# A change to a kernel

A Trainium2 kernel in Tile. Each change is traced through the code before it is run; then its result is given, and at the end why.

## The inputs

From the reference program:

~~~python
kernel_name = 'mk_gnn_preln_d2_gnn_r8_d3d61d'
~~~

The reference program's inputs, by name, type and shape:

~~~text
x: float32 [1250, 1024]
src: int32 [20000]
dst: int32 [20000]
edge_weight: float32 [20000]
L0_gnn_wenc: float32 [500, 1024]
L0_gnn_benc: float32 [500]
L0_gnn_wdec: float32 [1024, 500]
L0_gnn_bdec: float32 [1024]
L0_gnn_conv_weight: float32 [500, 500]
L0_gnn_lin_weight: float32 [500, 500]
L1_gnn_W: float32 [1024, 1024]
L1_gnn_b: float32 [1024]
~~~

## The kernel

This version passes the check below. Parts that the changes do not touch are left out, as marked.

~~~python
from contextlib import ExitStack
import concourse.bass as bass
import concourse.tile as tile
from concourse import mybir
from concourse.masks import make_identity
from concourse._compat import with_exitstack
F32 = mybir.dt.float32
FR = mybir.dt.float32r
F16 = mybir.dt.float16
BF16 = mybir.dt.bfloat16
I32 = mybir.dt.int32
AF = mybir.ActivationFunctionType
OP = mybir.AluOpType
AX = mybir.AxisListType
P = 128
# ... lines 16 to 22 stand in the diff
    tc: tile.TileContext,
    x: bass.AP,
    src: bass.AP,
    dst: bass.AP,
    edge_weight: bass.AP,
    wencT: bass.AP,
    benc: bass.AP,
    wdecT: bass.AP,
    bdec: bass.AP,
    conv: bass.AP,
    linT: bass.AP,
    w1T: bass.AP,
    b1: bass.AP,
    out: bass.AP,
):
    nc = tc.nc
    N, D = x.shape
    E = src.shape[0]
    EMB = conv.shape[0]
    T = 125
    NT = N // T
    KD = D // P
    EC = EMB // T
    CH = 2 * T
    NCH = N // CH
    HALF = D // 2
    GS = 5
    NG = N // GS
    NB = NG // T
    GRAN = 8
    WIN = P
    NW = (E - WIN) // GRAN + 1
    NS = E // GRAN
    PB = 5
    APARTS = ((0, 4), (4, 4), (8, 2))
# ... lines 58 to 71 stand in the diff
            i = self.free.pop(0)
            t = mem.tile(shape, dtype, tag=f"{self.tag}{i}", name=name)
            self.of[name] = i
            return t
# ... lines 76 to 138 stand in the diff
            nc.vector.bn_stats(st[:, i, :], xt[:, i * HALF : (i + 1) * HALF])
        nc.vector.bn_aggr(mv, st)
    def scale_of(mv, rs):
        ve = small.tile([T, 1], F32, name="ve")
        nc.vector.tensor_scalar_add(ve, mv[:, 1:2], EPS)
        nc.gpsimd.tensor_tensor(rs[:, 0:1], ve, half_neg[:T, 0:1], op=OP.pow)
        nc.vector.scalar_tensor_tensor(
            rs[:, 1:2], mv[:, 0:1], -1.0, rs[:, 0:1], op0=OP.mult, op1=OP.mult
        )
    def transposed(hn, hT, lT, at):
        for q in range(2):
            p = ps_t.tile([P, 4, T], F32, tag="pt", name="pt")
            for k in range(4):
                kk = 4 * q + k
                nc.tensor.transpose(p[:, k, :], hn[:, kk * P : (kk + 1) * P], ident[:T, :T])
# ... lines 154 to 161 stand in the diff
                    start=(part == 0 and n == 0), stop=(part == 2 and n == len(terms) - 1),
                )
    edges = {}
    def edge_starts():
        smp = const.tile([T, NS // T], F32, name="smp")
        nc.vector.tensor_copy(smp, dsb[:, :, 0])
        ps = [ps_t.tile([P, 4, T], F32, tag="pt", name=f"pstart{b}") for b in range(NB)]
        nj = NS // T // 2
        for h in range(2):
            cmp = big.tile([T, nj, NG], BF16, f"cmp{h}")
            for j in range(nj):
                jj = h * nj + j
                nc.vector.tensor_scalar(
                    cmp[:, j, :], thr[:T], smp[:, jj : jj + 1], None, op0=OP.is_gt
                )
            for b in range(NB):
                for j in range(nj):
                    nc.tensor.matmul(
                        ps[b][:T, 0, 0:1], cmp[:, j, b * T : (b + 1) * T], ones_b[:T],
                        start=(h == 0 and j == 0), stop=(h == 1 and j == nj - 1),
                    )
            big.give(f"cmp{h}")
        sf = const.tile([T, NB], F32, name="sf")
        row = const.tile([T, NB], I32, name="row")
        for b in range(NB):
            nc.vector.tensor_scalar(
                sf[:, b : b + 1], ps[b][:T, 0, 0:1], -1.0, 0.0, op0=OP.add, op1=OP.max
            )
        nc.vector.tensor_scalar(row, sf, float(NW - 1), None, op0=OP.min)
        edges["row"] = row
    def edge_gather():
        row = edges["row"]
        ed = big.tile([T, NB, 3, WIN], F32, "ed")
        for b in range(NB):
            nc.gpsimd.indirect_dma_start(
                out=ed[:, b].rearrange("p f e -> p (f e)"), out_offset=None,
                in_=win.rearrange("r f e -> r (f e)"),
                in_offset=bass.IndirectOffsetOnAxis(ap=row[:, b : b + 1], axis=0),
            )
        wk = big.tile([T, 7, NB, WIN], F32, "wk")
        sf, df, dd, m, a, key, r = (wk[:, i] for i in range(7))
        f5 = mid.tile([T, NB, 5, WIN], BF16, "f5")
        nc.vector.tensor_copy(sf, ed[:, :, 0, :].bitcast(I32))
        nc.vector.tensor_copy(df, ed[:, :, 1, :].bitcast(I32))
        nc.vector.tensor_tensor(
            dd, df, base_f.unsqueeze(2).to_broadcast([T, NB, WIN]), op=OP.subtract
        )
        nc.vector.tensor_scalar(m, dd, 0.0, None, op0=OP.is_ge)
        hit = const.tile([T, 1], F32, name="hit")
        nc.vector.scalar_tensor_tensor(
# ... lines 212 to 218 stand in the diff
        nc.vector.scalar_tensor_tensor(f5[:, :, 0, :], a, -float(T), sf, op0=OP.mult, op1=OP.add)
        nc.vector.scalar_tensor_tensor(key, a, float(GS), dd, op0=OP.mult, op1=OP.add)
        nc.vector.scalar_tensor_tensor(key, key, 1.0, m, op0=OP.add, op1=OP.mult)
        nc.vector.tensor_scalar(f5[:, :, 1, :], key, -1.0, None, op0=OP.add)
        w = ed[:, :, 2, :]
        nc.vector.tensor_copy(f5[:, :, 2, :], w)
        nc.vector.tensor_sub(r, w, f5[:, :, 2, :])
# ... lines 226 to 233 stand in the diff
                nc.tensor.transpose(p[:, f, :T], f5[:, b, f, :], ident_b[:T, :T])
            gs = slice(b * T, (b + 1) * T)
            nc.vector.tensor_copy(eb[:, gs], p[:, 0, :T].unsqueeze(2).to_broadcast([P, T, 2]))
            nc.vector.tensor_copy(ek[:, gs], p[:, 1, :T].unsqueeze(2).to_broadcast([P, T, 2]))
            for q in range(3):
# ... lines 239 to 265 stand in the diff
        )
        nc.vector.tensor_tensor(
            pairs(mv[:, :, 1:4, :]),
# ... lines 269 to 274 stand in the diff
            nc.tensor.matmul(
                p[:, g, :], left, mv[:, g, 0:2, :].rearrange("p q m -> p (q m)"),
                start=True, stop=False,
# ... lines 278 to 295 stand in the diff
        )
# ... lines 297 to 343 stand in the diff
        n = rows - (extra is not None)
        shape = view.shape[1:]
        size = 1
        for s in shape:
            size *= s
# ... lines 349 to 355 stand in the diff
        nc.gpsimd.tensor_sub(w[:, 1, :size], f[:, :size], w[:, 0, :size])
        mid.give(f"{name}f")
        return w
    def load_square(ap, name):
        v = ap.rearrange("(k p) e -> p k e", p=T)
        ws = [load_split(T, v[:, 2 * j : 2 * j + 2, :], f"{name}{j}") for j in range(2)]
# ... lines 362 to 368 stand in the diff
            p = ps_acc.tile([P, 512], F32, tag="acc", name="plin")
            product(
                p[:T, :CH],
                [
                    ([lin(k, s)[:, es] for s in range(2)], [hT[c][:, s, k, :] for s in range(2)])
                    for k in range(EC)
# ... lines 375 to 381 stand in the diff
            ns = slice(i * T, (i + 1) * T)
            product(
                p[:T, :EMB],
                [
                    ([hT[c][:, s, k, ns] for s in range(2)], [cv(k, s) for s in range(2)])
                    for k in range(EC)
                ],
# ... lines 389 to 396 stand in the diff
            terms = []
            for (a0, n), t in zip(APARTS, A[c]):
                for a in range(n):
                    s_ = a0 + a
                    terms.append(
                        (
                            [h2[s_ // 2][:, s, s_ % 2, es] for s in range(2)],
                            [t[:, s, a, :] for s in range(2)],
                        )
# ... lines 406 to 474 stand in the diff
            p = ps_acc.tile([P, 512], F32, tag="acc", name="pdec")
            terms = []
            for k in range(EC):
                r = T + (k == 0)
                terms.append(
                    (
                        [aggT[c][:r, s, k, ns] for s in range(2)],
                        [wdec[k][:r, s, cs] for s in range(2)],
                    )
                )
            product(p[:T, :], terms)
# ... lines 486 to 563 stand in the diff
@with_exitstack
def tile_any_edges(
    ctx: ExitStack,
    tc: tile.TileContext,
    x: bass.AP,
    src: bass.AP,
    dst: bass.AP,
    edge_weight: bass.AP,
    wencT: bass.AP,
    benc: bass.AP,
    wdecT: bass.AP,
    bdec: bass.AP,
    conv: bass.AP,
    linT: bass.AP,
    w1T: bass.AP,
    b1: bass.AP,
    out: bass.AP,
):
    nc = tc.nc
    N, D = x.shape
    E = src.shape[0]
    EMB = conv.shape[0]
    NN = N * N
    NT = -(-N // P)
    KD = D // P
    EC = 4
    EP = EMB // EC
    HALF = D // 2
    NC = -(-E // P)
    node_tiles = [(t * P, min(P, N - t * P)) for t in range(NT)]
    node_chunks = [(t, node_tiles[t : t + 4]) for t in range(0, NT, 4)]
    const = ctx.enter_context(tc.tile_pool(name="const", bufs=1))
    small = ctx.enter_context(tc.tile_pool(name="small", bufs=3))
    dram = ctx.enter_context(tc.tile_pool(name="dram", bufs=1, space=bass.MemoryType.DRAM))
    ps_acc = ctx.enter_context(tc.tile_pool(name="ps_acc", bufs=4, space=bass.MemoryType.PSUM))
    ps_t = ctx.enter_context(tc.tile_pool(name="ps_t", bufs=2, space=bass.MemoryType.PSUM))
    ps_mm = ctx.enter_context(tc.tile_pool(name="ps_mm", bufs=2, space=bass.MemoryType.PSUM))
    tables = [dram.tile([NN + P, 2], F32, name=f"table{r}") for r in range(TABLES)]
    key_d = dram.tile([NC, P], F32, name="key_d")
    ident = const.tile([P, P], F32, name="ident")
    make_identity(nc, ident)
    eps = const.tile([P, 1], F32, name="eps")
    nc.vector.memset(eps, EPS)
    x1 = [const.tile([P, D], F32, name=f"x1_{t}") for t in range(NT)]
    hh = const.tile([P, EC * N + NT * EMB], F32, tag="hh", name="hh")
    hlT = hh[:EP, : EC * N].rearrange("p (c n) -> p c n", c=EC)
    h2 = hh[:, EC * N :].rearrange("p (t e) -> p t e", t=NT)
    wts = const.tile([P, KD * EMB + 2 * EC * EMB], F32, tag="wts", name="wts")
    wenc_sb = wts[:, : KD * EMB].rearrange("p (k e) -> p k e", k=KD)
    conv_sb = wts[:EP, KD * EMB : KD * EMB + EC * EMB].rearrange("p (k e) -> p k e", k=EC)
    lin_sb = wts[:EP, KD * EMB + EC * EMB :].rearrange("p (k e) -> p k e", k=EC)
    wdec_sb = const.tile([EP, EC, D], F32, name="wdec_sb")
    benc_sb = const.tile([EP, EC], F32, name="benc_sb")
    bias_d = const.tile([P, D], F32, tag="bias", name="bias_d")
    def layernorm_stats(t, pt, mv):
        st = small.tile([P, 2, 6], F32, name="st")
        for i in range(2):
            nc.vector.bn_stats(st[:pt, i, :], x1[t][:pt, i * HALF : (i + 1) * HALF])
        nc.vector.bn_aggr(mv, st[:pt])
    def layernorm_scale(n, m, mv, rs):
        nc.scalar.activation(rs[:n, :m, 0], mv[:n, :m, 1], AF.Sqrt, bias=eps[:n], scale=1.0)
        nc.vector.reciprocal(rs[:n, :m, 0], rs[:n, :m, 0])
        nc.vector.scalar_tensor_tensor(
            rs[:n, :m, 1], mv[:n, :m, 0], -1.0, rs[:n, :m, 0], op0=OP.mult, op1=OP.mult
        )
    with tc.tile_pool(name="first", bufs=2) as work, tc.tile_pool(name="edges", bufs=1) as ep:
        zeros = ep.tile([P, N], F32, name="zeros")
        nc.gpsimd.memset(zeros, 0.0)
        ndiff = ep.tile([P, P], I32, name="ndiff")
        nc.gpsimd.iota(ndiff, pattern=[[1, P]], base=0, channel_multiplier=-1)
        spare_i = ep.tile([P, 1], I32, name="spare_i")
        nc.gpsimd.iota(spare_i, pattern=[[0, 1]], base=NN, channel_multiplier=1)
        for r in range(TABLES):
            rows = tables[r][:NN, :].rearrange("(s d) c -> s (d c)", s=N)
            for t, (n0, pt) in enumerate(node_tiles):
                for i in range(2):
                    nc.scalar.dma_start(rows[n0 : n0 + pt, i * N : (i + 1) * N], zeros[:pt, :])
            nc.scalar.dma_start(tables[r][NN:, :], zeros[:, :2])
        full, tail = E // P, E % P
        keycol = ep.tile([P, NC], F32, name="keycol")
        for c0 in range(0, NC, P):
# ... lines 645 to 647 left out
            for what, arr in (("s", src), ("d", dst)):
                e = work.tile([P, P], I32, tag=f"edge_{what}", name=f"edge_{what}{c0}")
# ... lines 650 to 657 left out
                ids.append(e)
            key = work.tile([P, P], F32, name=f"key{c0}", tag="key")
            nc.vector.scalar_tensor_tensor(
                key[:n], ids[0][:n], float(N), ids[1][:n], op0=OP.mult, op1=OP.add
            )
            nc.sync.dma_start(key_d[c0 : c0 + n, :], key[:n])
            pk = ps_t.tile([P, 4, P], F32, tag="pt", name=f"pk{c0}")
            nc.tensor.transpose(pk[:, 0, :n], key[:n, :], ident[:n, :n])
            nc.vector.tensor_copy(keycol[:, c0 : c0 + n], pk[:, 0, :n])
        count_w = ep.tile([P, P], F32, name="count_w")
        nc.vector.tensor_scalar(count_w, ndiff, 0.0, EARLIER, op0=OP.is_lt, op1=OP.mult)
# ... lines 669 to 684 left out
        def scatter(b):
# ... lines 686 to 699 left out
            for w in sorted({w for _, w in chunks}, reverse=True):
                c = [c for c, v in chunks if v == w]
                j, cs = slice(c[0] - c0, c[-1] + 1 - c0), slice(c[0], c[-1] + 1)
# ... lines 703 to 718 left out
        for t, (n0, pt) in enumerate(node_tiles):
# ... lines 720 to 727 left out
        def edges(n):
# ... lines 729 to 734 left out
        mv = ep.tile([P, NT, 2], F32, name="mv1")
        nc.vector.memset(mv, 0.0)
        rs = ep.tile([P, NT, 2], F32, name="rs1")
        for t, (n0, pt) in enumerate(node_tiles):
# ... lines 739 to 742 left out
        hT = ep.tile([EP, EC, N], F32, name="hT")
        for c0, tiles in [(t, node_tiles[t : t + 2]) for t in range(0, NT, 2)]:
# ... lines 745 to 747 left out
            for i, (n0, pt) in enumerate(tiles):
                t = c0 + i
                hn = work.tile([P, D], F32, tag="hn", name=f"hn{t}")
# ... lines 751 to 754 left out
                for g in range(2):
                    p = ps_t.tile([P, 4, P], F32, tag="pt", name=f"pt{t}_{g}")
                    for k in range(4):
                        kk = 4 * g + k
# ... lines 759 to 764 left out
            for ec in range(EC):
                p = ps_acc.tile([P, 512], F32, tag="acc", name=f"ph{c0}_{ec}")
# ... lines 767 to 771 left out
                nc.scalar.activation(
                    hT[:, ec, m0 : m0 + nodes], p[:EP, :nodes], AF.Sigmoid,
                    bias=benc_sb[:, ec : ec + 1], scale=1.0,
                )
            for i, (n0, pt) in enumerate(tiles):
                p = ps_mm.tile([P, 512], F32, tag="mm", name=f"ph2_{c0 + i}")
# ... lines 778 to 784 left out
                p = ps_acc.tile([P, 512], F32, tag="acc", name=f"pl{c0}_{ec}")
# ... lines 786 to 795 left out
    bias_1 = const.tile([P, D], F32, tag="bias", name="bias_1")
    nc.sync.dma_start(bias_1, b1.partition_broadcast(P))
    second = ctx.enter_context(tc.tile_pool(name="second", bufs=1))
# ... lines 799 to 803 left out
    rs2 = second.tile([P, NT, 2], F32, name="rs2")
    for n, (t0, tiles) in enumerate(node_chunks):
        m0 = tiles[0][0]
        nodes = sum(pt for _, pt in tiles)
        acc = [ps_acc.tile([P, 512], F32, tag="acc", name=f"pa{n}_{ec}") for ec in range(EC)]
        for s, (s0, sp) in enumerate(node_tiles):
            parts = []
            for r in range(TABLES):
                raw = second.tile([P, 512, 2], F32, tag="raw", bufs=4, name=f"raw{n}_{s}_{r}")
                view = tables[r][:NN, :].rearrange("(s d) c -> s d c", s=N)
# ... lines 814 to 824 left out
            p = ps_t.tile([P, 4, P], F32, tag="pt", name=f"pc{n}_{s}")
# ... lines 826 to 834 left out
        aggT = second.tile([EP, EC, 512], F32, tag="aggT", name=f"aggT{n}")
        for ec in range(EC):
# ... lines 837 to 839 left out
        for i, (n0, pt) in enumerate(tiles):
            t = t0 + i
            for half in range(2):
                p = ps_mm.tile([P, 512], F32, tag="mm", name=f"pd{t}_{half}")
                cols = slice(half * HALF, (half + 1) * HALF)
# ... lines 845 to 854 left out
    dinv = second.tile([P, NT], F32, name="dinv")
    nc.vector.tensor_reduce(dinv, degp, AX.X, OP.add)
    nc.scalar.activation(dinv, dinv, AF.Sqrt, bias=1.0, scale=1.0)
    nc.vector.reciprocal(dinv, dinv)
    for t, (n0, pt) in enumerate(node_tiles):
        nc.vector.tensor_add(cT[:pt, t, n0 : n0 + pt], cT[:pt, t, n0 : n0 + pt], ident[:pt, :pt])
    g = const.tile([P, NT, D], F32, tag="hh", name="g")
    for t, (n0, pt) in enumerate(node_tiles):
        hn = second.tile([P, D], F32, tag="raw", bufs=4, name=f"hn2_{t}")
# ... lines 864 to 867 left out
        for q in range(2):
            p = ps_t.tile([P, 4, P], F32, tag="pt", name=f"pt2_{t}_{q}")
            for k in range(4):
                kk = 4 * q + k
# ... lines 872 to 875 left out
        for half in range(2):
            cols = slice(half * HALF, (half + 1) * HALF)
            p = ps_mm.tile([P, 512], F32, tag="mm", name=f"pg{t}_{half}")
# ... lines 879 to 885 left out
    for t, (n0, pt) in enumerate(node_tiles):
        o = second.tile([P, D], F32, tag="raw", bufs=4, name=f"o{t}")
        for half in range(2):
            cols = slice(half * HALF, (half + 1) * HALF)
            p = ps_acc.tile([P, 512], F32, tag="acc", name=f"po{t}_{half}")
# ... lines 891 to 900 left out
def kernel(x, src, dst, edge_weight, L0_gnn_wenc, L0_gnn_benc, L0_gnn_wdec, L0_gnn_bdec,
# ... lines 902 to 914 left out
    for name, a in ins.items():
        a = _np.ascontiguousarray(a)
        arrays[f"in_{name}_dram"] = a
        args.append(nc.dram_tensor(f"in_{name}_dram", a.shape, mybir.dt.from_np(a.dtype), kind="ExternalInput").ap())
    args.append(nc.dram_tensor("out_0_dram", tuple(x.shape), F32, kind="ExternalOutput").ap())
# ... lines 920 to 925 left out
~~~

## The check

Each version is built for the chip and then run in the instruction-level simulator with its race detector on. The run must end, and the outputs must be finite and agree with the reference within bounds. A version can fail by a data race, a semaphore race, a deadlock, NaN or inf, wrong values, a read of memory that it has not written, or a refusal by the build. The simulator fills memory that was never written with NaN and refuses most reads of bytes that still belong to an earlier tile. Tile gives a tile its slot at its first write; tiles of one tag take their slots in the order in which the code first writes them, while other ready work may be reordered; a deadlock over slots is found when the kernel is built.

## Change 1, to the kernel above

~~~diff
--- before.py
+++ after.py
@@ -16,7 +16,7 @@
 EPS = 1e-5
 MAGIC = 1.5 * 2.0**23
 N_BIG = 18
-N_MID = 9
+N_MID = 14
 @with_exitstack
 def kernel_body(
     ctx: ExitStack,
@@ -58,14 +58,13 @@
     const = ctx.enter_context(tc.tile_pool(name="const", bufs=1))
     mem = ctx.enter_context(tc.tile_pool(name="mem", bufs=1))
     small = ctx.enter_context(tc.tile_pool(name="small", bufs=4))
-    oh = ctx.enter_context(tc.tile_pool(name="oh", bufs=2))
     dram = ctx.enter_context(tc.tile_pool(name="dram", bufs=1, space=bass.MemoryType.DRAM))
     ps_acc = ctx.enter_context(tc.tile_pool(name="ps_acc", bufs=4, space=bass.MemoryType.PSUM))
     ps_t = ctx.enter_context(tc.tile_pool(name="ps_t", bufs=2, space=bass.MemoryType.PSUM))
     ps_oh = ctx.enter_context(tc.tile_pool(name="ps_oh", bufs=2, space=bass.MemoryType.PSUM))
     class Slots:
-        def __init__(self, tag, n, free_bytes):
-            self.tag, self.free_bytes = tag, free_bytes
+        def __init__(self, tag, n):
+            self.tag = tag
             self.free = list(range(n))
             self.of = {}
         def tile(self, shape, dtype, name):
@@ -76,63 +75,38 @@
         def give(self, *names):
             for name in names:
                 self.free.append(self.of.pop(name))
-    big = Slots("big", N_BIG, 8192)
-    mid = Slots("mid", N_MID, 4096)
+    big = Slots("big", N_BIG)
+    mid = Slots("mid", N_MID)
     win = dram.tile([NW, 3, WIN], F32, name="win")
     x1_d = dram.tile([N, D], F32, name="x1_d")
     c_d = dram.tile([NT, T, N], BF16, name="c_d")
+    dinv_d = dram.tile([N], F32, name="dinv_d")
+    def move(dst_, src_):
+        n = dst_.shape[0]
+        m = n - n % 16
+        nc.sync.dma_start(dst_[:m], src_[:m])
+        if m < n:
+            nc.sync.dma_start(dst_[m:], src_[m:])
     wenc = []
     wenc_v = wencT.rearrange("(k p) e -> p k e", p=P)
     xs = {}
     def load_x(t):
         xs[t] = mid.tile([T, D], F32, f"x{t}")
-        nc.sync.dma_start(xs[t], x[t * T : (t + 1) * T, :])
+        move(xs[t], x[t * T : (t + 1) * T, :])
     def load_wenc(j):
         f = mid.tile([P, 2, EMB], F32, f"wencf{j}")
         nc.scalar.dma_start(f, wenc_v[:, 2 * j : 2 * j + 2, :])
         w = big.tile([P, 2, 2, EMB], FR, f"wenc{j}")
         nc.scalar.copy(w[:, 0], f)
-        nc.vector.tensor_sub(w[:, 1], f, w[:, 0])
+        (nc.vector if j % 2 == 0 else nc.gpsimd).tensor_sub(w[:, 1], f, w[:, 0])
         mid.give(f"wencf{j}")
         wenc.append(w)
-    dsb = const.tile([T, NS // T, GRAN], I32, name="dsb")
     load_x(0)
     load_x(1)
     ident = const.tile([P, P], F32, name="ident")
     make_identity(nc, ident)
-    ident_b = const.tile([P, P], BF16, name="ident_b")
-    nc.vector.tensor_copy(ident_b, ident)
-    for j in range(KD // 2):
-        load_wenc(j)
-    nc.sync.dma_start(dsb, dst.rearrange("(p j g) -> p j g", p=T, g=GRAN))
-    for i, a in enumerate((src, dst, edge_weight)):
-        v = bass.AP(a.tensor, a.offset, [[GRAN, NW], [1, WIN]])
-        if a.dtype != F32:
-            v = v.bitcast(F32)
-        nc.sync.dma_start(win[:, i, :], v)
-    benc_sb = const.tile([T, EC], F32, name="benc_sb")
-    nc.scalar.dma_start(benc_sb, benc)
     half_neg = const.tile([P, NT], F32, name="half_neg")
     nc.vector.memset(half_neg, -0.5)
-    ones_b = const.tile([P, 1], BF16, name="ones_b")
-    nc.vector.memset(ones_b, 1.0)
-    ones_f = const.tile([P, 1], F32, name="ones_f")
-    nc.vector.memset(ones_f, 1.0)
-    iota_i = const.tile([P, NG], I32, name="iota_i")
-    nc.gpsimd.iota(iota_i, pattern=[[GS, NG]], base=0, channel_multiplier=0)
-    thr = const.tile([P, NG], F16, name="thr")
-    nc.vector.tensor_copy(thr, iota_i)
-    iota_c = const.tile([P, P], I32, name="iota_c")
-    nc.gpsimd.iota(iota_c, pattern=[[1, P]], base=0, channel_multiplier=0)
-    cols = const.tile([P, P], BF16, name="cols")
-    nc.vector.tensor_copy(cols, iota_c)
-    base_i = const.tile([T, NB], I32, name="base_i")
-    nc.gpsimd.iota(base_i, pattern=[[GS * T, NB]], base=0, channel_multiplier=GS)
-    base_f = const.tile([T, NB], F32, name="base_f")
-    nc.vector.tensor_copy(base_f, base_i)
-    def pairs(ap):
-        names = "abcdef"[: len(ap.shape) - 1]
-        return ap.rearrange(f"{' '.join(names)} (y z) -> {' '.join(names)} y z", z=2)
     def stats(xt, mv):
         st = small.tile([T, 2, 6], F32, name="st")
         for i in range(2):
@@ -154,8 +128,59 @@
             ks = slice(4 * q, 4 * q + 4)
             nc.scalar.copy(hT[:, ks, at], p)
             nc.vector.tensor_sub(lT[:, ks, at], p, hT[:, ks, at])
+    hn = {}
+    def normed(c):
+        hi = big.tile([P, KD, CH], FR, f"hnh{c}")
+        lo = big.tile([P, KD, CH], FR, f"hnl{c}")
+        for i in range(2):
+            t = 2 * c + i
+            mv = small.tile([T, 2], F32, name="mv")
+            rs = small.tile([T, 2], F32, name="rs")
+            stats(xs[t], mv)
+            scale_of(mv, rs)
+            nc.scalar.activation(xs[t], xs[t], AF.Relu, bias=rs[:, 1:2], scale=rs[:, 0:1])
+            transposed(xs[t], hi, lo, slice(i * T, (i + 1) * T))
+            mid.give(f"x{t}")
+        hn[c] = (hi, lo)
+    for j in range(KD // 2):
+        load_wenc(j)
+    normed(0)
+    benc_sb = const.tile([T, EC], F32, name="benc_sb")
+    nc.sync.dma_start(benc_sb, benc)
+    dsb = const.tile([T, NS // T, GRAN], I32, name="dsb")
+    move(dsb, dst.rearrange("(p j g) -> p j g", p=T, g=GRAN))
+    load_x(2)
+    load_x(3)
+    for i, a in enumerate((src, dst, edge_weight)):
+        v = bass.AP(a.tensor, a.offset, [[GRAN, NW], [1, WIN]])
+        if a.dtype != F32:
+            v = v.bitcast(F32)
+        move(win[:, i, :], v)
+    ident_b = const.tile([P, P], BF16, name="ident_b")
+    nc.vector.tensor_copy(ident_b, ident)
+    ones_b = const.tile([P, 1], BF16, name="ones_b")
+    nc.vector.memset(ones_b, 1.0)
+    ones_f = const.tile([P, 1], F32, name="ones_f")
+    nc.vector.memset(ones_f, 1.0)
+    ints = mid.tile([P, 512], I32, "ints")
+    nc.gpsimd.iota(ints[:, :NG], pattern=[[GS, NG]], base=0, channel_multiplier=0)
+    thr = const.tile([P, NG], F16, name="thr")
+    nc.vector.tensor_copy(thr, ints[:, :NG])
+    nc.gpsimd.iota(ints[:, NG : NG + P], pattern=[[1, P]], base=0, channel_multiplier=0)
+    cols = const.tile([P, P], BF16, name="cols")
+    nc.vector.tensor_copy(cols, ints[:, NG : NG + P])
+    nc.gpsimd.iota(
+        ints[:T, NG + P : NG + P + NB], pattern=[[GS * T, NB]], base=0, channel_multiplier=GS
+    )
+    base_f = const.tile([T, NB], F32, name="base_f")
+    nc.vector.tensor_copy(base_f, ints[:T, NG + P : NG + P + NB])
+    mid.give("ints")
+    def pairs(ap):
+        names = "abcdef"[: len(ap.shape) - 1]
+        return ap.rearrange(f"{' '.join(names)} (y z) -> {' '.join(names)} y z", z=2)
+    PARTS = ((0, 0), (0, 1), (1, 0))
     def product(p, terms):
-        for part, (i, j) in enumerate(((0, 0), (0, 1), (1, 0))):
+        for part, (i, j) in enumerate(PARTS):
             for n, (left, right) in enumerate(terms):
                 nc.tensor.matmul(
                     p, left[i], right[j],
@@ -212,7 +237,6 @@
             m.rearrange("p b e -> p (b e)"), dd.rearrange("p b e -> p (b e)"), float(GS),
             m.rearrange("p b e -> p (b e)"), op0=OP.is_lt, op1=OP.mult, accum_out=hit,
         )
-        edges["hit"] = hit
         nc.vector.tensor_scalar(a, sf, 1.0 / T, -0.496, op0=OP.mult, op1=OP.add)
         nc.vector.tensor_scalar(a, a, MAGIC, None, op0=OP.add)
         nc.vector.tensor_scalar(a, a, -MAGIC, None, op0=OP.add)
@@ -226,8 +250,9 @@
         nc.vector.tensor_copy(f5[:, :, 3, :], r)
         nc.vector.tensor_sub(f5[:, :, 4, :], r, f5[:, :, 3, :])
         eb = const.tile([P, NG, 2], BF16, name="eb")
-        ek = const.tile([P, NG, 2], BF16, name="ek")
-        ew = const.tile([P, NG, 3, 2], BF16, name="ew")
+        ed4 = mid.tile([P, NG * 8], BF16, "ed4")
+        ek = ed4[:, : NG * 2].rearrange("p (g z) -> p g z", z=2)
+        ew = ed4[:, NG * 2 :].rearrange("p (g q z) -> p g q z", q=3, z=2)
         for b in range(NB):
             p = ps_t.tile([P, 5, T + 1], BF16, tag="pt", name=f"pe{b}")
             for f in range(5):
@@ -239,27 +264,29 @@
                 nc.vector.tensor_copy(
                     ew[:, gs, q], p[:, 2 + q, :T].unsqueeze(2).to_broadcast([P, T, 2])
                 )
-        edges.update(eb=eb, ek=ek, ew=ew)
+        hp = ps_t.tile([P, 4, T], F32, tag="pt", name="hp")
+        nc.tensor.matmul(hp[:1, 0, 0:1], hit, ones_f[:T], start=True, stop=True)
+        hit_i = const.tile([1, 1], I32, name="hit_i")
+        nc.vector.tensor_copy(hit_i, hp[:1, 0, 0:1])
+        edges.update(eb=eb, ek=ek, ew=ew, hit=hit_i)
         big.give("ed", "wk")
         mid.give("f5")
     A = {}
     C = {}
     degp = const.tile([T, NT, NT], F32, name="degp")
-    def begin_a(c):
-        A[c] = [big.tile([T, 2, n, CH], FR, f"A{c}_{i}") for i, (_, n) in enumerate(APARTS)]
-    def end_a(c):
-        big.give(*(f"A{c}_{i}" for i in range(len(APARTS))))
-    def adjacency(c, i):
-        g0 = (c * CH) // GS + i * PB
-        gs = slice(g0, g0 + PB)
-        M = GS * NT
+    M = GS * NT
+    STEPS = CH // (PB * GS)
+    built = []
+    def one_hots(n):
+        gs = slice(n * PB, (n + 1) * PB)
         eb, ek, ew = edges["eb"], edges["ek"], edges["ew"]
-        bo = oh.tile([P, PB, P], BF16, name="bo")
+        t = mid.tile([P, PB * (P + 4 * M)], BF16, f"oh{n}")
+        bo = t[:, : PB * P].rearrange("p (g b) -> p g b", g=PB)
+        mv = t[:, PB * P :].rearrange("p (g q m) -> p g q m", g=PB, q=4)
         nc.vector.tensor_tensor(
             pairs(bo), pairs(cols).unsqueeze(1).to_broadcast([P, PB, P // 2, 2]),
             eb[:, gs].unsqueeze(2).to_broadcast([P, PB, P // 2, 2]), op=OP.is_equal,
         )
-        mv = oh.tile([P, PB, 4, M], BF16, name="mv")
         nc.vector.tensor_tensor(
             pairs(mv[:, :, 0, :]), pairs(cols[:, :M]).unsqueeze(1).to_broadcast([P, PB, M // 2, 2]),
             ek[:, gs].unsqueeze(2).to_broadcast([P, PB, M // 2, 2]), op=OP.is_equal,
@@ -269,6 +296,12 @@
             pairs(mv[:, :, 0, :]).unsqueeze(2).to_broadcast([P, PB, 3, M // 2, 2]),
             ew[:, gs].unsqueeze(3).to_broadcast([P, PB, 3, M // 2, 2]), op=OP.mult,
         )
+        built.append((n, bo, mv))
+    def adjacency():
+        n, bo, mv = built.pop(0)
+        c, i = divmod(n, STEPS)
+        if i == 0:
+            A[c] = [big.tile([T, 2, m, CH], FR, f"A{c}_{q}") for q, (_, m) in enumerate(APARTS)]
         p = ps_oh.tile([P, PB, 2 * M], F32, name="poh")
         for g in range(PB):
             left = bo[:, g, :]
@@ -278,18 +311,17 @@
             )
             nc.tensor.matmul(p[:, g, M:], left, mv[:, g, 2, :], start=False, stop=False)
             nc.tensor.matmul(p[:, g, M:], left, mv[:, g, 3, :], start=False, stop=True)
+        mid.give(f"oh{n}")
         v = p[:T].rearrange("p g (w a d) -> p w a g d", w=2, d=GS)
         at = slice(i * PB * GS, (i + 1) * PB * GS)
-        for (a0, n), t in zip(APARTS, A[c]):
-            hi, lo = (
-                t[:, s, :, at].rearrange("p a (g d) -> p a g d", d=GS) for s in range(2)
-            )
-            nc.scalar.copy(hi, v[:, 1, a0 : a0 + n])
-            nc.vector.tensor_sub(lo, v[:, 1, a0 : a0 + n], hi)
+        for (a0, m), t in zip(APARTS, A[c]):
+            hi, lo = (t[:, s, :, at].rearrange("p a (g d) -> p a g d", d=GS) for s in range(2))
+            nc.scalar.copy(hi, v[:, 1, a0 : a0 + m])
+            nc.vector.tensor_sub(lo, v[:, 1, a0 : a0 + m], hi)
         per = T // (PB * GS)
-        j, k = divmod(c * (CH // (PB * GS)) + i, per)
+        j, k = divmod(n, per)
         if k == 0:
-            C[j] = oh.tile([T, NT, T], BF16, name="cnt")
+            C[j] = mid.tile([T, NT, T], BF16, f"cnt{j}")
         nc.scalar.copy(
             C[j][:, :, k * PB * GS : (k + 1) * PB * GS].rearrange("p a (g d) -> p a g d", d=GS),
             v[:, 0],
@@ -297,47 +329,55 @@
         if k == per - 1:
             nc.vector.tensor_add(C[j][:, j, :], C[j][:, j, :], ident_b[:T, :T])
             nc.vector.tensor_reduce(degp[:, :, j], C[j], AX.X, OP.add)
-            nc.sync.dma_start(c_d[:, :, j * T : (j + 1) * T].rearrange("a p d -> p a d"), C[j])
-    todo_a = [(c, i) for c in range(NCH) for i in range(CH // (PB * GS))]
-    def more_a(n):
-        for _ in range(n):
-            c, i = todo_a.pop(0)
-            if i == 0:
-                begin_a(c)
-            adjacency(c, i)
+            move(c_d[:, :, j * T : (j + 1) * T].rearrange("a p d -> p a d"), C[j])
+            mid.give(f"cnt{j}")
+    todo = list(range(NG // PB))
+    owed = [0.0]
+    def edge_work(n):
+        owed[0] += n
+        while owed[0] >= 1 - 1e-6 and (todo or built):
+            owed[0] -= 1
+            if todo:
+                one_hots(todo.pop(0))
+            while len(built) > (1 if todo else 0):
+                adjacency()
     hT = {}
-    def encode(c):
-        hi = big.tile([P, KD, CH], FR, f"hnh{c}")
-        lo = big.tile([P, KD, CH], FR, f"hnl{c}")
-        for i in range(2):
-            t = 2 * c + i
-            mv = small.tile([T, 2], F32, name="mv")
-            rs = small.tile([T, 2], F32, name="rs")
-            stats(xs[t], mv)
-            scale_of(mv, rs)
-            nc.scalar.activation(xs[t], xs[t], AF.Relu, bias=rs[:, 1:2], scale=rs[:, 0:1])
-            transposed(xs[t], hi, lo, slice(i * T, (i + 1) * T))
-            mid.give(f"x{t}")
-        h = big.tile([T, 2, EC, CH], FR, f"hT{c}")
-        hf = mid.tile([T, EC, CH], F32, f"hf{c}")
-        for ec in range(EC):
-            p = ps_acc.tile([P, 512], F32, tag="acc", name="penc")
-            es = slice(ec * T, (ec + 1) * T)
-            product(
-                p[:T, :CH],
-                [
-                    ([wenc[k // 2][:, s, k % 2, es] for s in range(2)], (hi[:, k, :], lo[:, k, :]))
-                    for k in range(KD)
-                ],
-            )
-            nc.scalar.activation(
-                hf[:, ec, :], p[:T, :CH], AF.Sigmoid, bias=benc_sb[:, ec : ec + 1], scale=1.0
-            )
-        nc.scalar.copy(h[:, 0], hf)
-        nc.vector.tensor_sub(h[:, 1], hf, h[:, 0])
-        hT[c] = h
+    def encoded(c, ec, p):
+        hf = mid.tile([T, CH], F32, f"hf{c}_{ec}")
+        nc.scalar.activation(
+            hf, p[:T, :CH], AF.Sigmoid, bias=benc_sb[:, ec : ec + 1], scale=1.0
+        )
+        nc.scalar.copy(hT[c][:, 0, ec, :], hf)
+        nc.vector.tensor_sub(hT[c][:, 1, ec, :], hf, hT[c][:, 0, ec, :])
+        mid.give(f"hf{c}_{ec}")
+    def encode(c, between):
+        hi, lo = hn[c]
+        hT[c] = big.tile([T, 2, EC, CH], FR, f"hT{c}")
+        def left(k, ec, s):
+            return wenc[k // 2][:, s, k % 2, ec * T : (ec + 1) * T]
+        if c == 0:
+            ps = [ps_acc.tile([P, 512], F32, tag="acc", name="penc") for _ in range(EC)]
+            for k in range(KD):
+                for ec in range(EC):
+                    for n, (i, j) in enumerate(PARTS):
+                        nc.tensor.matmul(
+                            ps[ec][:T, :CH], left(k, ec, i), (hi, lo)[j][:, k, :],
+                            start=(k == 0 and n == 0), stop=(k == KD - 1 and n == 2),
+                        )
+                if k == 3:
+                    between(0)
+            for ec in range(EC):
+                encoded(c, ec, ps[ec])
+        else:
+            for ec in range(EC):
+                p = ps_acc.tile([P, 512], F32, tag="acc", name="penc")
+                product(
+                    p[:T, :CH],
+                    [([left(k, ec, s) for s in range(2)], (hi[:, k, :], lo[:, k, :])) for k in range(KD)],
+                )
+                encoded(c, ec, p)
+                between(ec)
         big.give(f"hnh{c}", f"hnl{c}")
-        mid.give(f"hf{c}")
     def load_split(rows, view, name, extra=None):
         f = mid.tile([rows, 1024], F32, f"{name}f")
         w = big.tile([rows, 2, 1024], FR, name)
@@ -349,7 +389,7 @@
         fv = f[:n, :size]
         if len(shape) == 2:
             fv = fv.rearrange("p (a b) -> p a b", a=shape[0])
-        nc.sync.dma_start(fv, view)
+        move(fv, view)
         if extra is not None:
             nc.sync.dma_start(f[n:rows, :size], extra.rearrange("(a b) -> a b", a=1))
         nc.scalar.copy(w[:, 0, :size], f[:, :size])
@@ -362,7 +402,7 @@
         return lambda k, s: ws[k // 2][:, s, (k % 2) * EMB : (k % 2 + 1) * EMB]
     hl = {}
     h2 = {}
-    def linear(c, lin):
+    def linear(c, lin, between):
         hl[c] = mid.tile([T, EC, CH], F32, f"hl{c}")
         for ec in range(EC):
             es = slice(ec * T, (ec + 1) * T)
@@ -375,7 +415,8 @@
                 ],
             )
             nc.scalar.copy(hl[c][:, ec, :], p[:T, :CH])
-    def convolve(c, cv):
+            between()
+    def convolve(c, cv, between):
         h2[c] = big.tile([T, 2, 2, EMB], FR, f"h2_{c}")
         for i in range(2):
             p = ps_acc.tile([P, 512], F32, tag="acc", name="pconv")
@@ -389,8 +430,10 @@
             )
             nc.scalar.copy(h2[c][:, 0, i, :], p[:T, :EMB])
             nc.vector.tensor_sub(h2[c][:, 1, i, :], p[:T, :EMB], h2[c][:, 0, i, :])
+            between()
         big.give(f"hT{c}")
-    def aggregate(c):
+    aggT = {}
+    def aggregate(c, between):
         for ec in range(EC):
             es = slice(ec * T, (ec + 1) * T)
             p = ps_acc.tile([P, 512], F32, tag="acc", name="pagg")
@@ -406,69 +449,76 @@
                     )
             product(p[:T, :CH], terms)
             nc.vector.tensor_add(hl[c][:, ec, :], hl[c][:, ec, :], p[:T, :CH])
-        end_a(c)
-    edge_starts()
-    for c in range(NCH):
-        if c == 1:
-            edge_gather()
-        if c + 1 < NCH:
-            load_x(2 * c + 2)
-            load_x(2 * c + 3)
-        if c == 3:
-            lin = load_square(linT, "lin")
-        encode(c)
-        if c >= 3:
-            more_a(5)
-    big.give(*(f"wenc{j}" for j in range(KD // 2)))
-    cv = load_square(conv, "conv")
-    for c in range(NCH):
-        linear(c, lin)
-        more_a(2)
-    big.give("lin0", "lin1")
-    for c in range(NCH):
-        convolve(c, cv)
-        more_a(2)
-    big.give("conv0", "conv1")
-    wdec_v = wdecT.rearrange("(k p) e -> p k e", p=T)
-    wdec = [
-        load_split(T + (k == 0), wdec_v[:, k, :], f"wdec{k}", bdec if k == 0 else None)
-        for k in range(EC)
-    ]
-    w1_v = w1T.rearrange("(k p) e -> p k e", p=P)
-    w1 = []
-    aggT = {}
+            between()
+        big.give(*(f"A{c}_{i}" for i in range(len(APARTS))))
     def split_agg(c):
         a = big.tile([T + 1, 2, EC, CH], FR, f"agg{c}")
         nc.gpsimd.memset(a[96:, 0, 0, :].bitcast(F32), 1.0)
         nc.gpsimd.memset(a[96:, 1, 0, :].bitcast(F32), 0.0)
-        nc.scalar.copy(a[:T, 0], hl[c])
-        nc.vector.tensor_sub(a[:T, 1], hl[c], a[:T, 0])
+        for ec in range(EC):
+            nc.scalar.copy(a[:T, 0, ec], hl[c][:, ec])
+            nc.vector.tensor_sub(a[:T, 1, ec], hl[c][:, ec], a[:T, 0, ec])
         mid.give(f"hl{c}")
         aggT[c] = a
     for c in range(NCH):
-        aggregate(c)
-        if todo_a:
-            more_a(10)
-        if c >= 2:
-            for _ in range(2):
-                k = len(w1)
-                w1.append(load_split(P, w1_v[:, k, :], f"w1_{k}"))
-    big.give(*(f"h2_{c}" for c in range(NCH)))
-    while len(w1) < KD:
+        def between(ec):
+            if ec == 0 and c + 1 < NCH:
+                normed(c + 1)
+                if c + 2 < NCH:
+                    load_x(2 * c + 4)
+                    load_x(2 * c + 5)
+            if c == 0 and ec == 0:
+                edge_starts()
+            if c == 1 and ec == 1:
+                edge_gather()
+            if c >= 3:
+                edge_work(10 / 8)
+        encode(c, between)
+        if c == 3:
+            lin = load_square(linT, "lin")
+    big.give(*(f"wenc{j}" for j in range(KD // 2)))
+    cv = load_square(conv, "conv")
+    for c in range(NCH):
+        linear(c, lin, lambda: edge_work(0.5))
+    big.give("lin0", "lin1")
+    for c in range(NCH):
+        convolve(c, cv, lambda: edge_work(1))
+    big.give("conv0", "conv1")
+    wdec_v = wdecT.rearrange("(k p) e -> p k e", p=T)
+    wdec = []
+    def load_wdec():
+        k = len(wdec)
+        wdec.append(load_split(T + (k == 0), wdec_v[:, k, :], f"wdec{k}", bdec if k == 0 else None))
+    w1_v = w1T.rearrange("(k p) e -> p k e", p=P)
+    w1 = []
+    def load_w1():
         k = len(w1)
         w1.append(load_split(P, w1_v[:, k, :], f"w1_{k}"))
+    for c in range(NCH):
+        aggregate(c, lambda: edge_work(20 / 16))
+        if c >= 3:
+            load_wdec()
+            load_wdec()
+    big.give(*(f"h2_{c}" for c in range(NCH)))
     dinv = const.tile([T, NT], F32, name="dinv")
     deg = const.tile([T, NT], F32, name="deg")
     nc.vector.tensor_reduce(deg, degp, AX.X, OP.add)
     nc.gpsimd.tensor_tensor(dinv, deg, half_neg[:T], op=OP.pow)
+    nc.sync.dma_start(dinv_d.rearrange("(t p) -> p t", p=T), dinv)
     split_agg(0)
     rs2 = const.tile([T, NT, 2], F32, name="rs2")
+    y = []
+    load_x(0)
+    load_x(1)
     for t in range(NT):
         c, i = divmod(t, 2)
         if i == 0 and c + 1 < NCH:
             split_agg(c + 1)
+        if t + 2 < NT:
+            load_x(t + 2)
+        if 4 <= t < 6:
+            load_w1()
         ns = slice(i * T, (i + 1) * T)
-        load_x(t)
         xt = xs[t]
         for half in range(2):
             cs = slice(half * HALF, (half + 1) * HALF)
@@ -486,78 +536,123 @@
             nc.vector.tensor_add(xt[:, cs], xt[:, cs], p[:T, :])
         mv = small.tile([T, 2], F32, name="mv")
         stats(xt, mv)
+        move(x1_d[t * T : (t + 1) * T, :], xt)
         scale_of(mv, rs2[:, t, :])
         nc.vector.tensor_scalar(
             rs2[:, t, :], rs2[:, t, :], dinv[:, t : t + 1], None, op0=OP.mult
         )
-        nc.sync.dma_start(x1_d[t * T : (t + 1) * T, :], xt)
+        yf = mid.tile([T, D], F32, f"yf{t}")
+        nc.scalar.activation(yf, xt, AF.Relu, bias=rs2[:, t, 1:2], scale=rs2[:, t, 0:1])
         mid.give(f"x{t}")
+        yt = big.tile([T, 2, D], FR, f"y{t}")
+        nc.scalar.copy(yt[:, 0], yf)
+        nc.vector.tensor_sub(yt[:, 1], yf, yt[:, 0])
+        mid.give(f"yf{t}")
+        y.append(yt)
         if i == 1:
             big.give(f"agg{c}")
     big.give(*(f"wdec{k}" for k in range(EC)))
+    mid.give("ed4")
+    CPARTS = ((0, 4), (4, 4), (8, 2))
+    ct = {}
+    sc = const.tile([T, NT], F32, name="sc")
     b1_sb = mid.tile([T, D], F32, "b1")
     nc.sync.dma_start(b1_sb, b1.partition_broadcast(T))
-    g = []
-    for t in range(NT):
-        xt = mid.tile([T, D], F32, f"y{t}")
-        nc.sync.dma_start(xt, x1_d[t * T : (t + 1) * T, :])
-        nc.scalar.activation(xt, xt, AF.Relu, bias=rs2[:, t, 1:2], scale=rs2[:, t, 0:1])
-        hi = mid.tile([P, KD, T], FR, f"yh{t}")
-        lo = mid.tile([P, KD, T], FR, f"yl{t}")
-        transposed(xt, hi, lo, slice(0, T))
-        mid.give(f"y{t}")
-        tb = mid.tile([T, D], F32, f"tb{t}")
-        nc.gpsimd.tensor_scalar(tb, b1_sb, dinv[:, t : t + 1], None, op0=OP.mult)
-        gt = big.tile([T, 2, D], FR, f"g{t}")
-        for half in range(2):
+    dinv_b = [mid.tile([T, N // 2], F32, f"dinv_b{q}") for q in range(2)]
+    for q in range(2):
+        nc.sync.dma_start(
+            dinv_b[q], dinv_d[q * (N // 2) : (q + 1) * (N // 2)].partition_broadcast(T)
+        )
+    def counts(c):
+        ct[c] = [mid.tile([T, m, CH], FR, f"ct{c}_{q}") for q, (_, m) in enumerate(CPARTS)]
+        for i in range(2):
+            t = 2 * c + i
+            cr = mid.tile([T, N], BF16, f"cr{t}")
+            move(cr, c_d[t])
+            for k0, m in ((0, 4), (4, 4), (8, 2)):
+                p = ps_t.tile([P, 4, 2 * T], BF16, tag="pt", name="pct")
+                for k in range(m):
+                    kk = k0 + k
+                    nc.tensor.transpose(
+                        p[:T, k, :T], cr[:, kk * T : (kk + 1) * T], ident_b[:T, :T]
+                    )
+                nc.scalar.copy(ct[c][k0 // 4][:, :, i * T : (i + 1) * T], p[:T, :m, :T])
+            sp = small.tile([T, 2], F32, name="sp")
+            for q in range(2):
+                junk = mid.tile([T, N // 2], F32, f"junk{t}_{q}")
+                nc.vector.scalar_tensor_tensor(
+                    junk, cr[:, q * (N // 2) : (q + 1) * (N // 2)], 1.0, dinv_b[q],
+                    op0=OP.mult, op1=OP.mult, accum_out=sp[:, q : q + 1],
+                )
+                mid.give(f"junk{t}_{q}")
+            mid.give(f"cr{t}")
+            nc.vector.tensor_add(sc[:, t : t + 1], sp[:, 0:1], sp[:, 1:2])
+            nc.vector.tensor_scalar(
+                sc[:, t : t + 1], sc[:, t : t + 1], dinv[:, t : t + 1], None, op0=OP.mult
+            )
+    z = {}
+    def gathered(c):
+        z[c] = [mid.tile([P, 2, 2, CH], FR, f"z{c}_{q}") for q in range(KD // 2)]
+        groups = [list(range(4)), [4], [5], [6], [7]] if c == 0 else [[m] for m in range(KD)]
+        for ms in groups:
+            ps = [ps_acc.tile([P, 512], F32, tag="acc", name="pz") for _ in ms]
+            for k in range(NT):
+                for m, p in zip(ms, ps):
+                    for s in range(2):
+                        nc.tensor.matmul(
+                            p[:, :CH], y[k][:, s, m * P : (m + 1) * P], ct[c][k // 4][:, k % 4, :],
+                            start=(k == 0 and s == 0), stop=(k == NT - 1 and s == 1),
+                        )
+            for m, p in zip(ms, ps):
+                nc.scalar.copy(z[c][m // 2][:, 0, m % 2, :], p[:, :CH])
+                nc.vector.tensor_sub(
+                    z[c][m // 2][:, 1, m % 2, :], p[:, :CH], z[c][m // 2][:, 0, m % 2, :]
+                )
+        mid.give(*(f"ct{c}_{q}" for q in range(len(CPARTS))))
+    def finish(c):
+        tiles = [(2 * c + i, half) for i in range(2) for half in range(2)]
+        x1 = {}
+        for i in range(2):
+            t = 2 * c + i
+            x1[t] = mid.tile([T, D], F32, f"res{t}")
+            move(x1[t], x1_d[t * T : (t + 1) * T, :])
+            nc.vector.scalar_tensor_tensor(
+                x1[t], b1_sb, sc[:, t : t + 1], x1[t], op0=OP.mult, op1=OP.add
+            )
+        ps = {th: ps_acc.tile([P, 512], F32, tag="acc", name="pout") for th in tiles}
+        def mm(th, m, n):
+            t, half = th
+            i, j = PARTS[n]
+            nc.tensor.matmul(
+                ps[th][:T, :], z[c][m // 2][:, i, m % 2, (t % 2) * T : (t % 2 + 1) * T],
+                w1[m][:, j, half * HALF : (half + 1) * HALF],
+                start=(m == 0 and n == 0), stop=(m == KD - 1 and n == 2),
+            )
+        for m in range(KD // 2):
+            for th in tiles:
+                for n in range(3):
+                    mm(th, m, n)
+        for th in tiles:
+            t, half = th
+            for m in range(KD // 2, KD):
+                for n in range(3):
+                    mm(th, m, n)
             cs = slice(half * HALF, (half + 1) * HALF)
-            p = ps_acc.tile([P, 512], F32, tag="acc", name="pw1")
-            product(
-                p[:T, :],
-                [
-                    ((hi[:, k, :], lo[:, k, :]), [w1[k][:, s, cs] for s in range(2)])
-                    for k in range(KD)
-                ],
-            )
-            nc.vector.tensor_add(tb[:, cs], tb[:, cs], p[:T, :])
-            nc.scalar.copy(gt[:, 0, cs], tb[:, cs])
-            nc.vector.tensor_sub(gt[:, 1, cs], tb[:, cs], gt[:, 0, cs])
-        mid.give(f"yh{t}", f"yl{t}", f"tb{t}")
-        g.append(gt)
-    big.give(*(f"w1_{k}" for k in range(KD)))
-    for t in range(NT):
-        cr = mid.tile([T, N], BF16, f"cr{t}")
-        nc.sync.dma_start(cr, c_d[t])
-        ct = big.tile([T, NT, T], FR, f"ct{t}")
-        for q in range(2):
-            p = ps_t.tile([P, 5, T + 1], BF16, tag="pt", name="pct")
-            for k in range(5):
-                kk = 5 * q + k
-                nc.tensor.transpose(p[:T, k, :T], cr[:, kk * T : (kk + 1) * T], ident_b[:T, :T])
-            nc.scalar.copy(ct[:, 5 * q : 5 * q + 5, :], p[:T, :, :T])
-        mid.give(f"cr{t}")
-        xt = mid.tile([T, D], F32, f"z{t}")
-        nc.sync.dma_start(xt, x1_d[t * T : (t + 1) * T, :])
-        for half in range(2):
-            cs = slice(half * HALF, (half + 1) * HALF)
-            p = ps_acc.tile([P, 512], F32, tag="acc", name="pout")
-            for k in range(NT):
-                for s in range(2):
-                    nc.tensor.matmul(
-                        p[:T, :], ct[:, k, :], g[k][:, s, cs],
-                        start=(k == 0 and s == 0), stop=(k == NT - 1 and s == 1),
-                    )
             nc.vector.scalar_tensor_tensor(
-                xt[:, cs], p[:T, :], dinv[:, t : t + 1], xt[:, cs], op0=OP.mult, op1=OP.add
-            )
-            nc.sync.dma_start(out[t * T : (t + 1) * T, cs], xt[:, cs])
-        mid.give(f"z{t}")
-        big.give(f"ct{t}")
-    hp = ps_t.tile([P, 4, T], F32, tag="pt", name="hp")
-    nc.tensor.matmul(hp[:1, 0, 0:1], edges["hit"], ones_f[:T], start=True, stop=True)
-    hit_i = const.tile([1, 1], I32, name="hit_i")
-    nc.vector.tensor_copy(hit_i, hp[:1, 0, 0:1])
-    return nc.values_load(hit_i, min_val=0, max_val=E)
+                x1[t][:, cs], ps[th][:T, :], dinv[:, t : t + 1], x1[t][:, cs],
+                op0=OP.mult, op1=OP.add,
+            )
+            move(out[t * T : (t + 1) * T, cs], x1[t][:, cs])
+        mid.give(*(f"res{2 * c + i}" for i in range(2)), *(f"z{c}_{q}" for q in range(KD // 2)))
+    counts(0)
+    while len(w1) < KD:
+        load_w1()
+    for c in range(NCH):
+        gathered(c)
+        if c + 1 < NCH:
+            counts(c + 1)
+        finish(c)
+    return nc.values_load(edges["hit"], min_val=0, max_val=E)
 TABLES = 2
 BLK = 8
 EARLIER = 1024.0
~~~

### Trace

1. Hunks in order.
   - N_MID goes from 9 to 14. Pool `oh` is dropped. `Slots` loses `free_bytes`.
   - DRAM tile `dinv_d` and helper `move` (split at a multiple of 16 rows) are new. Setup is reordered and `normed` is split out of `encode`. Three iotas share mid tile `ints`.
   - `ek`/`ew` move to mid `ed4`. `hp` and `hit_i` move into `edge_gather`.
   - `adjacency` splits into `one_hots` (mid `oh{n}`) and `adjacency` (mid `cnt{j}`), driven by `edge_work`.
   - `encode(0)` runs k outermost over four `acc` banks. `linear`, `convolve` and `aggregate` take `between`.
   - The residual loop writes `y{t}` (big). The tail becomes `counts`, `gathered`, `finish`.

2. Sizes. T=125. KD=8 and EC=4 fit the chunk plan, giving D=1024 and EMB=500. `APARTS` covers 10 tiles, so NT=10, N=1250, CH=250, NCH=5, NG=250, NB=2, M=50, STEPS=10 and 50 edge steps.

3. SBUF space, in bytes per partition.
   - big: at most 18*8192=147456. The largest tiles, `y{t}` and `w1` among them, take 2*1024*4=8192.
   - mid: at most 14*4096=57344. `oh` is 5*(128+200)*2=3280, `ed4` 4000, `ct` 4000, `z` 4000, `cnt` 2500.
   - const, rounded to 32: ident 512, ident_b 256, thr 512, cols 256, eb 1024, degp 416, rs2 96, dinv, deg, sc and half_neg 4*64=256, about eight small ones 256. `dsb` is E/125*4. `cmp` fits 8192 for E up to 32000, and dsb is then at most 1024, smp 128. Sum about 4736.
   - small: five 64- or 32-byte tags, 192*4=768.
   - Total about 210304, against about 208 KiB. It fits, with under 3 KiB spare. The largest doubt is a hidden const allocation.

4. Does `big` ever run out (pop from an empty list)?
   - wenc 4, hn0 2, hT0, hn1 2, cmp 1: 10. In c=1: wenc 4, hT0-1, hn1 2, hn2 2, ed, wk = 12.
   - c=3: wenc 4, hT 4, hn3 2, hn4 2, A0 3 = 15. After hn3 is given 13, `lin` makes 15, hT4 makes 16, then gives bring 10, conv 12.
   - `edge_work` arithmetic: 8 calls of 1.25 issue one-hots 0..9, adjacency 0..8. Linear adds 10 (A1: 15 held). Lin given: 13. Convolve 0: h2_0 and A2 at step 20 give 17, the peak there.
   - Aggregate 0 starts at 14 and A3 makes 17. Then it falls.
   - Residual loop: wdec 4, agg at most 2, y up to 10, w1 2. t=8..9 holds 4+1+10+2=17. After gives, 12. Six more w1 make exactly 18. Closed.

5. Does `mid` run out?
   - Encode holds x pair, ed4, oh 2, cnt, hf: under 8. Aggregate: ed4, hl 5, oh 2, cnt, one f: 10.
   - Tail: b1, dinv_b 2, ct 3 = 6. z0 4 = 10, ct given 7, ct1 10, cr and junk 12, then res 2 = 12. Limit 14. Closed.

6. Is each adjacency block complete before its aggregate? Aggregate 0 starts with one-hots to 29 and adjacency to 28, so A0 (0..9) and A1 (10..19) are done. Aggregates 0 to 3 each issue 1,1,1,2 steps. After aggregate 0 adjacency reaches 33, after 1 reaches 38, after 2 reaches 43; A2 and A3 (30..39) are done when needed. In aggregate 3 `todo` empties at step 49 and `while len(built) > (1 if todo else 0)` flushes both. A4 is complete.

7. Is any slot given back before its last access? `mid.give(f"oh{n}")` follows the last matmul reading `bo`/`mv`; later lines read `p` but neither `bo` nor `mv`. `ed4` is given after all edge steps. `cnt{j}` is given after its `move`. `x{t}` is given after the store to `x1_d` and the read into `yf`. `ct` is given after the last matmul. All accessors precede the give in code order, so no slot wait points backwards.

8. PSUM. `encode(0)` holds all four `acc` banks while `between(0)` runs. That calls `normed(1)` (tag `pt`) and `edge_starts` (two `pt` tiles live, nothing else taking `pt` inside it). Neither takes `acc`, so no cycle. The open groups sit in separate banks, which the Trainium skill's PSUM page requires for simultaneous `start` groups on the same quadrants, as here.
   `finish` likewise opens four groups in four banks. `pct` is 4*250*2=2000 bytes, one bank. The same page says a 2-byte transpose of odd count zeroes the following half-word. The stride is 2T=250 elements, so element 125 is padding, and each slot starts at a multiple of 500 bytes.

9. `x2`, `x3` for `normed(1)`: `load_x(2)`, `load_x(3)` come before the loop. `between` in trip c loads 2c+4 and 2c+5 after `normed(c+1)`: trip 2 loads 8 and 9, used in trip 3. The residual loop reloads 0 and 1, then t+2. Every reader has a writer.
   `ints` ranges 0..249, 250..377, 378..379 are each written before their copy.

10. `move` coverage: 125 rows become 112 and 13, 128 rows stay one. For `win`, both sides have NW rows. Union equals the original transfer. The `c_d` view has p first, so it cuts the right dimension.

11. Algebra of the tail. The old code used out = x1 + dinv_r * sum_k C[r,k](y_k W1 + dinv_k b1). Now `ct` has partition = column node, free = row node. `gathered` gives z[feat,row] = sum_k y[k,feat] C[row,k]. `finish` multiplies z.T by w1 in three split terms. `sc` is dinv_r times the accumulated sum of C*dinv over both halves of 625. `x1 + b1*sc` then adds psum*dinv. Equal. dinv>0 lets Relu take the scaled `rs2`. Counts are small integers, so bf16 and FR hold them exactly.

12. Operand legality. GpSimd `tensor_sub` for odd j reads SBUF only, in the same form as `load_split`. The `accum_out` form reads SBUF bf16 and fp32. `hp` writes one fp32 element, copied by VectorE to `hit_i` before `values_load`.
    The store `dinv_d.rearrange("(t p) -> p t", p=T)` has a strided last dimension. The Trainium skill's DMA page says this lowers to one descriptor per element, 1250 here: slow, not wrong. The one-dimensional DRAM tile is a new form whose acceptance the printed lines do not settle. The reload into `dinv_b` follows through tracked DRAM tile accesses.

13. Weighing. No fault was found on any schedule. The riskiest new access is the `dinv_d` round trip, closed by the store preceding `dinv_b` in code on the same DRAM tile. The residual risks are a build refusal over that tile's shape or stride, and the thin SBUF margin. The forecast is that the version will pass.

Verdict before the run: it passes the check (chance of passing: 77 in 100).

### Result

The version passed the check.

## Why change 1 passed

A near version read memory that it had not written, or went out of bounds:

~~~text
RuntimeError: Attempt to read data for sbuf tensor A4_0_3058 (id: 203) accessed memory that's potentially conflicting with
  - conv1_1409 (line 72, id: 145)
~~~

From that version to this one:

~~~diff
--- before.py
+++ after.py
@@ -340,5 +340,5 @@
             if todo:
                 one_hots(todo.pop(0))
-            if len(built) > 1 or not todo:
+            while len(built) > (1 if todo else 0):
                 adjacency()
     hT = {}
~~~

The place that could most easily have broken is the one-step lag between `one_hots` and `adjacency`. Before the aggregates, `edge_work` issues 10 + 10 + 10 = 30 one-hot steps, with adjacency one behind. Aggregates 0 to 3 make 16 calls of 20/16, which add 20. In the last call of aggregate 3 `todo` empties with steps 48 and 49 in `built`. `while len(built) > (1 if todo else 0)` drains both, so all ten steps of A4 (40 to 49) are written before `aggregate(4)`.

The near version's `if len(built) > 1 or not todo:` runs `adjacency()` once, for step 48. Step 49, which writes `at` = 225 to 249 of every A4 part, would come only in `between()` after the first `ec` of `aggregate(4)`, whose product already reads those columns. The message fits: A4_0 is read where its big slot still holds `conv1`, given before A4 was taken. It names both tiles but not the columns; the count supplies these. The deciding rules are the code's own order of calls and the checker's rule on bytes of an earlier tile. In straight code, as here, Tile by itself orders a read after a write only if the write is already traced.

The trace in hindsight. The forecast was right. Step 6 decided it: it counted 28, 33, 38 and 43 as the last adjacency steps and quoted the loop that flushes both entries; the recount agrees. Step 13 ranked the `dinv_d` round trip as riskiest, while the near version broke at the flush that step 6 had closed.

The recount gives 210304 bytes, peaks of 18 big slots and 12 mid slots, as written. Step 2's D and EMB are inferred, though the list of inputs prints them. The pass settles for the build the doubts on SBUF space and on the one-dimensional `dinv_d` tile; the 1250 descriptors were not run on a chip.

To carry over. When a producer is queued one step behind its builder, count the steps at the call where the work list empties, and check that the whole backlog is drained before the first consumer of the last block.
